# A change to a kernel

A Trainium2 kernel in raw Bass. Each change is traced through the code before it is run; then its result is given, and at the end why.

## The inputs

The reference program's inputs, by name, type and shape:

~~~text
r_dense: float32 [2048, 13]
r_sparse: int32 [2048, 26]
L0_rec_tables: float32 [26, 1250, 32]
L0_rec_lin_sparse_w: float32 [26, 1250]
L0_rec_lin_dense_w: float32 [13]
L0_rec_conv1_w: float32 [128, 676]
L0_rec_conv1_b: float32 [128]
L0_rec_conv2_w: float32 [128, 1664]
L0_rec_conv2_b: float32 [128]
L0_rec_cin_w: float32 [128, 1]
L0_rec_cin_b: float32 [1]
L0_rec_W1: float32 [845, 1024]
L0_rec_b1: float32 [1024]
L0_rec_W2: float32 [1024, 512]
L0_rec_b2: float32 [512]
L0_rec_W3: float32 [512, 256]
L0_rec_b3: float32 [256]
L0_rec_deep_w: float32 [256, 1]
L0_rec_deep_b: float32 [1]
L0_rec_bias: float32 [1]
~~~

## The kernel

This version passes the check below. Parts that the changes do not touch are left out, as marked.

~~~python
from contextlib import ExitStack
import numpy as np
import concourse.bass as bass
from concourse import mybir
F32 = mybir.dt.float32
F32R = mybir.dt.float32r
I32 = mybir.dt.int32
ALU = mybir.AluOpType
ACT = mybir.ActivationFunctionType
AX_X = mybir.AxisListType.X
P = 128
B, M, V, D, ND = 2048, 26, 1250, 32, 13
ROW = D + 1
TILES = B // P
STEP_D = 8
STEPS = D // STEP_D
Q = STEP_D // 2
COLS = STEP_D * P
CHUNK = 512
H = 64
PAIRS = M // 2
K1 = 3
NU = PAIRS + K1
F1N, F2N, F3N = 1024, 512, 256
KD = 7
DEEP_ROWS = M * ROW + ND
LAST_E = M * ROW - (KD - 1) * P
LAST_K = LAST_E + ND
GROUPS = B // CHUNK
QUARTER = P // 4
PAIR_ROWS = ((1, slice(QUARTER, 3 * QUARTER)), (0, slice(0, QUARTER)), (0, slice(3 * QUARTER, P)))
def second_of_pair(p):
    return int(QUARTER <= p < 3 * QUARTER)
ACCS = [(0, m) for m in range(F1N // P)] + [(1, m) for m in range(F2N // P)] + [(2, m) for m in range(F3N // P)]
LAYER_ROWS = (KD, F1N // P, F2N // P)
HIDDEN = (F1N + F2N) // P
assert len(ACCS) % 2 == 0
PER_GROUP = 14
PART = 16
ORDER = [3, 10, 4, 0, 7, 11, 5, 1, 8, 2, 9, 12, 6]
BY_PE = (3, 4, 7, 8, 9, 10)
assert sorted(ORDER) == list(range(PAIRS))
BY_DMA = tuple(n for n in range(PAIRS) if n not in BY_PE)
STEP_WORK = (
    ("fill", (("K", 0), ("K", 1), ("K", 2))),
    ("of_last", (9, 10, 11, 12)),
    ("fill", (("T", 0), ("D", 0), ("D", 1))),
    ("first", 0),
    ("fill", (3, 4)),
    ("of_this", (0, 1, 2)),
    ("first", 1),
    ("fill", (7, 8)),
    ("of_this", (3, 4)),
    ("fill", (9, 10)),
    ("of_this", (5, 6, 7, 8)),
)
LEFT = STEP_WORK[1][1]
SL_DEEP = 2
DEEP_PARTS = range(0, 4), range(4, KD)
SLOTS = 3
PRO_FILLS = 6
DUMPS = 2
def step_fills(sl, ahead):
    fills = [use for kind, what in STEP_WORK if kind == "fill" for use in what]
    if ahead == 0 and sl == STEPS - 1:
        fills = [use for use in fills if not is_k(use)]
    if ahead == 0 and sl >= STEPS - 2:
        fills = [use for use in fills if not is_t(use)]
    if ahead == 0 or sl != SL_DEEP:
        fills = [use for use in fills if not is_d(use)]
    return fills
def is_k(use):
    return isinstance(use, tuple) and use[0] == "K"
def is_t(use):
    return isinstance(use, tuple) and use[0] == "T"
def is_d(use):
    return isinstance(use, tuple) and use[0] == "D"
def is_product(use):
    return isinstance(use, int)
def group_of(n):
    return int(2 * ORDER[n] >= PER_GROUP)
assert all(group_of(BY_PE[i]) != group_of(BY_PE[i + 1]) for i in range(0, len(BY_PE), 2))
def fill_at(sl, use, ahead):
    return sum(len(step_fills(i, ahead)) for i in range(sl)) + step_fills(sl, ahead).index(use)
# ... lines 85 to 87 left out
    return (past + here)[len(past) + place - SLOTS]
TILE_FILLS = sum(len(step_fills(sl, 1)) for sl in range(STEPS))
assert TILE_FILLS % SLOTS == 0 and PRO_FILLS % SLOTS == 0
AHEAD = 6, 14, 20
assert AHEAD[-1] <= M
def feature_pairs():
    rows = [(k, p) for k in range(K1) for p in range(P)]
    pairs = {(0, h): (h, h) for h in range(M)}
    free = [r for r in rows if r not in pairs]
    for h in range(M):
        for m in range(h + 1, M):
            pairs[free.pop(0)] = (h, m)
    return pairs
def build(nc, table, sparse, dense_t, lin_dense, pair_a, pair_b, diag_a, diag_b, w2rows, conv1_b, conv2_b,
          cin_w, scalars, W1, b1, W2, b2, W3, b3, deep_w, select, ident_f, out):
    with ExitStack() as ctx:
        def sb(name, shape, dt=F32):
            return ctx.enter_context(nc.sbuf_tensor(name, shape, dt))
        def pb(name, shape, dt=F32):
            return ctx.enter_context(nc.psum_tensor(name, shape, dt))
        def sem(name):
            return ctx.enter_context(nc.semaphore(name))
        deep_t = sb("deep_t", [P, KD, B])
        sum1 = sb("sum1", [P, B])
        sum2 = sb("sum2", [P, B])
        lin_sum = sb("lin_sum", [P, TILES])
        idf = sb("idf", [P, P])
# ... lines 115 to 127 left out
        IDX_N = TILES * M
# ... lines 129 to 139 left out
        def sc(name, shape, dt=F32):
            return cin.enter_context(nc.sbuf_tensor(name, shape, dt))
        idx_all = sc("idx_all", [P, TILES, M], I32)
        idx_stage = sc("idx_stage", [P, M], I32)
        emb = sc("emb", [P, 2 * PER_GROUP, ROW])
        halves = sc("halves", [P, D, 2, 2, PART], F32R)
        idr = sc("idr", [P, P], F32R)
        sel = sc("sel", [P, NU, P], F32R)
        w1s = sc("w1s", [P, K1, P])
        w2s = sc("w2s", [P, PAIRS, H])
# ... lines 150 to 152 left out
        x0t = [sc(f"x0t{i}", [P, CHUNK], F32R) for i in range(STEPS)]
        xk = [sc(f"xk{i}", [P, COLS]) for i in range(2)]
        r1 = sc("r1", [P, STEPS, CHUNK])
# ... lines 156 to 166 left out
        bc = [pb(f"bc{i}", [P, COLS]) for i in range(SLOTS)]
        xn = pb("xn", [P, CHUNK])
        y2 = pb("y2", [P, CHUNK])
        x0_rows = nc.dram_tensor("x0_rows", (TILES, M * ROW, P), F32, kind="Internal").ap()
        idx_loaded = sem("idx_loaded")
        sel_loaded = sem("sel_loaded")
        w1_loaded = sem("w1_loaded")
        w2_loaded = sem("w2_loaded")
        deep_loaded = sem("deep_loaded")
# ... lines 176 to 179 left out
        w1_step = sem("w1_step")
        pads_cleared = sem("pads_cleared")
        sel_rounded = sem("sel_rounded")
        bias_summed = sem("bias_summed")
        idx_staged = sem("idx_staged")
        pool_held = sem("pool_held")
        sp_held = sem("sp_held")
        gathered = sem("gathered")
        high_made = sem("high_made")
        low_made = sem("low_made")
        lin_done = sem("lin_done")
        x0t_copied = sem("x0t_copied")
        deep_copied = sem("deep_copied")
        dumped = sem("dumped")
        spread = [sem(f"spread{i}") for i in range(len(BY_DMA))]
        filled = sem("filled")
# ... lines 196 to 200 left out
        xn_read = sem("xn_read")
        y2_read = sem("y2_read")
        r1_step = sem("r1_step")
# ... lines 204 to 215 left out
        ALL_STEPS = TILES * STEPS
        def filled_by(t, sl, use, ahead):
            return t * TILE_FILLS + (PRO_FILLS + fill_at(sl, use, ahead) + 1)
        def slot_of(sl, use, ahead):
            return fill_at(sl, use, ahead) % SLOTS
        def squared_by(s, k):
            return s * K1 + (K1 + k + 1)
        def multiplied_by(s, n):
            return s * PAIRS + (n + 1)
        def contracted_by(s, n):
            return s * PAIRS + (n + 1)
        def k_contracted_by(s, c):
            return s * 2 + (2 + c + 1)
        def product(n):
            return hp[BY_PE.index(n)] if n in BY_PE else xb[BY_DMA.index(n)]
        GATHERED = 16 * M
        FOLDS = 2
        SUMS = STEPS - 1 + FOLDS
        def part_view(i, c):
            return halves[:, c:D:2, :, i, 0:PER_GROUP].rearrange("p (s q) g m -> p s q g m", q=Q)
        def numbers(c):
            return emb[:, :, 0:D].rearrange("p (g m) (s c q) -> p c s q g m", m=PER_GROUP, c=2, q=Q)[:, c, :, :, :, :]
        def over_tiles(eng, tile):
            tile(0, True, 2)
            with eng.Fori(1, TILES - 2) as t:
                tile(t, False, 2)
            tile(TILES - 2, False, 1)
            tile(TILES - 1, False, 0)
        N_ACC = len(ACCS)
        def over_groups(eng, group):
            group(0, True, False)
            with eng.Fori(1, GROUPS - 1) as g:
                group(g, False, False)
            group(GROUPS - 1, False, True)
        X_AFTER = {F1N // P + i: range(2 * i, min(2 * i + 2, KD)) for i in range(-(-KD // 2))}
        def x_tile(k):
            return slice(0, LAST_K if k == KD - 1 else P)
        def weights_by(g, a):
            return g * (16 * N_ACC // 2) + 16 * (a // 2 + 1)
        block = ctx.enter_context(nc.Block())
        SEL_LOADED, W1_LOADED, W2_LOADED, DEEP_LOADED, END_LOADED = 48, 80, 48, 64, 112
        @block.sync
        def _(sp):
            sp.dma_start(raw_idx, sparse.rearrange("(t p) m -> p t m", p=P)).then_inc(idx_loaded, 16)
            sp.dma_start(idf[:, :], ident_f).then_inc(sel_loaded, 16)
            for i in range(2):
                half = slice(i * NU // 2, (i + 1) * NU // 2)
                sp.dma_start(hp[i][:, :].rearrange("p (u o) -> p u o", o=P), select[:, half, :]).then_inc(sel_loaded, 16)
            for dst, src in ((bias1[:, :], conv1_b.rearrange("(p o) -> p o", o=1)), (w1a, pair_a), (w1b, pair_b),
                             (da, diag_a), (db, diag_b)):
# ... lines 266 to 279 left out
            def load_weights(a):
                layer, m = ACCS[a]
                sp.dma_start(w_raw[a % 2][:, 0:LAYER_ROWS[layer], :], (W1, W2, W3)[layer][m]).then_inc(w_loaded[a % 2], 16)
            load_weights(0)
            def hold():
                sp.sem_inc(sp_held, 1)
            def dump(t):
                sp.wait_ge(deep_copied, t * 2 + 2)
                hold()
                cols = bass.ds(t * P, P)
                sp.dma_start(x0_rows[bass.ds(t, 1), 0:(KD - 1) * P, :].rearrange("t (k p) b -> p (t k) b", p=P),
                             deep_t[:, 0:KD - 1, cols]).then_inc(dumped, 16)
                sp.dma_start(x0_rows[bass.ds(t, 1), (KD - 1) * P:M * ROW, :].rearrange("t p b -> p (t b)"),
                             deep_t[0:LAST_E, KD - 1, cols]).then_inc(dumped, 16)
            def await_dump(t):
                sp.wait_ge(dumped, t * (16 * DUMPS) + 16 * DUMPS)
                hold()
            def spread_by_dma(t, sl, i):
                for f, parts in PAIR_ROWS:
                    first = (2 * ORDER[BY_DMA[i]] + f) * ROW + sl * STEP_D
                    row = x0_rows[bass.ds(t, 1), first:first + STEP_D, :].rearrange("t d b -> t (d b)")
                    sp.dma_start(xb[i][parts, :], row.to_broadcast([parts.stop - parts.start, COLS])).then_inc(spread[i], 16)
            def tile(t, is_first, ahead):
                for sl in range(STEPS):
                    s = t * STEPS + sl
                    if sl == SL_DEEP + 1 and ahead > 0:
                        dump(t + 1)
                    for i, n in enumerate(BY_DMA):
                        if not (is_first and sl == 0):
                            sp.wait_ge(contracted, contracted_by(s - 1, n))
                            hold()
                        spread_by_dma(t, sl, i)
                if ahead > 0:
                    await_dump(t + 1)
            dump(0)
            await_dump(0)
            over_tiles(sp, tile)
            sp.wait_ge(contracted, ALL_STEPS * PAIRS)
            load_weights(1)
            def deep_group(g, is_first, is_last):
                for a in range(N_ACC):
                    if not (is_last and a + 2 >= N_ACC):
# ... lines 322 to 326 left out
            sp.dma_start(out.rearrange("(g n) -> g n", n=CHUNK),
                         orow[0:32 * (GROUPS - 1) + 1:32, :]).then_inc(stored, 16)
            sp.wait_ge(stored, 16)
        @block.gpsimd
        def _(pool):
            nc.gpsimd.iota(field_base, [[0, TILES], [V, M]], base=0, channel_multiplier=0).then_inc(iota_done, 1)
            nc.gpsimd.memset(halves[:, :, :, :, :].bitcast(F32), 0.0).then_inc(pads_cleared, 1)
            nc.gpsimd.memset(emb[:, M:2 * PER_GROUP, :], 0.0).then_inc(pads_cleared, 1)
            def hold():
                pool.sem_inc(pool_held, 1)
            def stage(t):
                hold()
                nc.gpsimd.tensor_copy(idx_stage[:, :], idx_all[:, bass.ds(t, 1), :].rearrange("p a m -> p (a m)")).then_inc(idx_staged, 1)
                pool.wait_ge(idx_staged, t + 1)
                hold()
            def gather(fields):
                for m in fields:
                    nc.gpsimd.indirect_dma_start(
                        out=emb[:, m, :], out_offset=None, in_=table,
                        in_offset=bass.IndirectOffsetOnAxis(ap=idx_stage[:, m:m + 1], axis=0)).then_inc(gathered, 16)
            def make_low(t):
                pool.wait_ge(high_made, t * 2 + 2)
                for c in range(2):
                    nc.gpsimd.tensor_tensor(part_view(1, c), numbers(c), part_view(0, c), ALU.subtract).then_inc(low_made, 1)
            def add_up(t, sl, r, step, read, each, out_sum):
                s = t * STEPS + sl
                pool.wait_ge(read, s * each + each)
                if sl > 1:
                    pool.wait_ge(step, t * SUMS + (sl - 1))
                nc.gpsimd.tensor_tensor(r[:, 0, :], r[:, 0, :], r[:, sl, :], ALU.add).then_inc(step, 1)
                if sl == STEPS - 1:
                    pool.wait_ge(step, t * SUMS + (STEPS - 1))
                    nc.gpsimd.tensor_tensor(r[:, 0, 0:2 * P], r[:, 0, 0:2 * P], r[:, 0, 2 * P:4 * P], ALU.add).then_inc(step, 1)
                    pool.wait_ge(step, t * SUMS + STEPS)
                    nc.gpsimd.tensor_tensor(out_sum[:, bass.ds(t * P, P)], r[:, 0, 0:P], r[:, 0, P:2 * P], ALU.add).then_inc(step, 1)
            pool.wait_ge(idx_step, 4)
            stage(0)
            gather(range(M))
            make_low(0)
            def free_emb(t, dense_turned):
                pool.wait_ge(filled, dense_turned)
                pool.wait_ge(lin_done, t + 1)
                pool.wait_ge(low_made, t * 2 + 2)
                stage(t + 1)
            free_emb(0, 3)
            gather(range(AHEAD[2]))
            def tile(t, is_first, ahead):
                if not is_first:
                    add_up(t - 1, STEPS - 1, r2, r2_step, y2_read, 1, sum2)
                if ahead > 0:
                    gather(range(AHEAD[2], M))
                add_up(t, 1, r1, r1_step, xn_read, 2, sum1)
                if ahead > 0:
                    make_low(t + 1)
                add_up(t, 2, r1, r1_step, xn_read, 2, sum1)
                add_up(t, 1, r2, r2_step, y2_read, 1, sum2)
                if ahead > 1:
                    free_emb(t + 1, filled_by(t, SL_DEEP, ("D", 1), ahead))
                    gather(range(AHEAD[0]))
                add_up(t, 3, r1, r1_step, xn_read, 2, sum1)
                if ahead > 1:
                    gather(range(AHEAD[0], AHEAD[1]))
                add_up(t, 2, r2, r2_step, y2_read, 1, sum2)
                if ahead > 1:
                    gather(range(AHEAD[1], AHEAD[2]))
            over_tiles(pool, tile)
            add_up(TILES - 1, STEPS - 1, r2, r2_step, y2_read, 1, sum2)
        @block.vector
        def _(dve):
# ... lines 396 to 419 left out
            def sum_linear(t):
                dve.wait_ge(gathered, t * GATHERED + GATHERED)
                nc.vector.tensor_reduce(lin_sum[:, bass.ds(t, 1)], emb[:, 0:M, D], AX_X, ALU.add).then_inc(lin_done, 1)
            sum_linear(0)
            def tile(t, is_first, ahead):
                for sl in range(STEPS):
                    s = t * STEPS + sl
                    start = is_first and sl == 0
                    for n in range(PAIRS):
                        if n == 0:
                            dve.wait_ge(xk_made, s * 2 + 2)
                        if n in BY_PE:
                            dve.wait_ge(filled, filled_by(t, sl, n, ahead))
                            if not start:
                                dve.wait_ge(contracted, contracted_by(s - 1, n))
                            x = bc[slot_of(sl, n, ahead)]
                        else:
                            i = BY_DMA.index(n)
                            dve.wait_ge(spread[i], s * (16 * len(PAIR_ROWS)) + 16 * len(PAIR_ROWS))
                            x = xb[i]
                        nc.vector.tensor_tensor(product(n)[:, :], x[:, :], xk[sl % 2][:, :], ALU.mult).then_inc(multiplied, 1)
                        if n == 8 and sl == 1 and ahead > 0:
                            sum_linear(t + 1)
            over_tiles(dve, tile)
            def lower_x(g, k):
                dve.wait_ge(x_high, g * KD + (k + 1))
                rows = x_tile(k)
                nc.vector.tensor_tensor(x_lo[rows, k, :], deep_t[rows, k, bass.ds(g * CHUNK, CHUNK)], x_hi[rows, k, :],
                                        ALU.subtract).then_inc(x_low, 1)
# ... lines 449 to 468 left out
            over_groups(dve, deep_group)
        @block.tensor
        def _(pe):
            def turn_x0(slot, sl):
                for q in range(Q):
                    d = sl * STEP_D + 2 * q
                    last = nc.tensor.matmul(bc[slot][:, q * P:(q + 1) * P],
                                            halves[:, d:d + 2, :, :, :].rearrange("p c g i m -> p (c g i m)"),
                                            idr[:, :], start=True, stop=True)
                last.then_inc(filled, 1)
            def turn_deep(slot, ks):
                rows = emb[:, 0:M, :].rearrange("p m e -> p (m e)")
                for at, k in enumerate(ks):
                    n = min(P, M * ROW - k * P)
                    last = nc.tensor.transpose(bc[slot][0:n, at * P:(at + 1) * P], rows[:, k * P:k * P + n], idf[:, :])
                last.then_inc(filled, 1)
            def spread_pair(n, slot, x):
                for c in range(2):
                    first = H * c + (H // 2) * group_of(n)
                    rows = slice(first, first + H // 2)
                    last = nc.tensor.matmul(bc[slot][:, c * CHUNK:(c + 1) * CHUNK], sel[rows, ORDER[n], :], x[rows, :],
                                            start=True, stop=True)
                last.then_inc(filled, 1)
            def spread_sum(k, slot, x):
                for c in range(2):
                    rows = slice(H * c, H * c + H)
                    last = nc.tensor.matmul(bc[slot][:, c * CHUNK:(c + 1) * CHUNK], sel[rows, PAIRS + k, :], x[rows, :],
                                            start=True, stop=True)
                last.then_inc(filled, 1)
# ... lines 498 to 508 left out
            def slot_free(t, sl, use, is_first, ahead):
# ... lines 510 to 515 left out
                if is_product(held):
                    pe.wait_ge(multiplied, multiplied_by(s, held))
                elif is_k(held):
                    pe.wait_ge(squared, squared_by(s, held[1]))
                elif is_t(held):
                    pe.wait_ge(x0t_copied, s + 3)
                else:
                    pe.wait_ge(deep_copied, t * 2 + (3 + held[1]))
            def fill(t, sl, use, ahead):
                slot = slot_of(sl, use, ahead)
                s = t * STEPS + sl
                if is_product(use):
                    spread_pair(use, slot, x0t[sl])
                elif is_k(use):
                    if use[1] == 0:
                        pe.wait_ge(x0t_copied, s + 2)
                    spread_sum(use[1], slot, x0t[(sl + 1) % STEPS])
                elif is_t(use):
                    if sl == 2:
                        pe.wait_ge(low_made, t * 2 + 4)
                    turn_x0(slot, (sl + 2) % STEPS)
                else:
                    turn_deep(slot, DEEP_PARTS[use[1]])
            pe.wait_ge(sel_rounded, 3)
            pe.wait_ge(low_made, 2)
            turn_x0(0, 0)
            turn_x0(1, 1)
            turn_deep(2, range(KD))
            for k in range(K1):
                pe.wait_ge(x0t_copied, min(k + 1, 2))
                if k == 2:
                    pe.wait_ge(deep_copied, 2)
                spread_sum(k, k, x0t[0])
            pe.wait_ge(w1_step, 7)
            pe.wait_ge(squared, K1)
            contract_k(0)
# ... lines 552 to 555 left out
            def tile(t, is_first, ahead):
                for sl in range(STEPS):
                    s = t * STEPS + sl
                    start = is_first and sl == 0
                    final = ahead == 0 and sl == STEPS - 1
                    there = step_fills(sl, ahead)
                    for kind, what in STEP_WORK:
                        if kind == "fill":
                            uses = [use for use in what if use in there]
                            for use in uses:
                                if is_product(use):
                                    slot_free(t, sl, use, is_first, ahead)
                            for use in uses:
                                if not is_product(use):
                                    slot_free(t, sl, use, is_first, ahead)
                                fill(t, sl, use, ahead)
                        elif kind == "of_last" and not start:
                            for n in what:
                                pe.wait_ge(multiplied, multiplied_by(s - 1, n))
                                contract(n)
                        elif kind == "of_this":
                            if what[0] == 0 and not start:
                                pe.wait_ge(y2_read, s)
                            for n in what:
                                pe.wait_ge(multiplied, multiplied_by(s, n))
                                contract(n)
                        elif kind == "first" and not final:
                            if what == 0:
                                pe.wait_ge(squared, squared_by(s, K1 - 1))
                            pe.wait_ge(xn_read, s * 2 + (2 + what))
                            contract_k(what)
                    if final:
                        for n in LEFT:
                            pe.wait_ge(multiplied, multiplied_by(s, n))
                            contract(n)
# ... lines 591 to 628 left out
            for c in range(CHUNK // P):
                for g in range(GROUPS):
                    t = g * (CHUNK // P) + c
                    last = nc.tensor.matmul(xn[32 * g:32 * g + 1, c * P:(c + 1) * P], lin_sum[:, t:t + 1], idf[:, :],
                                            start=False, stop=True, skip_group_check=True)
            last.then_inc(out_ready, 1)
        @block.scalar
        def _(act):
            act.wait_ge(sel_loaded, SEL_LOADED)
            nc.scalar.activation(idr[:, :], idf[:, :], ACT.Copy).then_inc(sel_rounded, 1)
            for i in range(2):
                half = slice(i * NU // 2, (i + 1) * NU // 2)
                nc.scalar.activation(sel[:, half, :], hp[i][:, :].rearrange("p (u o) -> p u o", o=P), ACT.Copy).then_inc(sel_rounded, 1)
            act.wait_ge(w1_loaded, W1_LOADED)
            nc.scalar.activation(xk[0][:, 0:1], bias1[:, :], ACT.Sigmoid)
            def make_high(t):
                act.wait_ge(gathered, t * GATHERED + GATHERED)
                for c in range(2):
                    nc.scalar.activation(part_view(0, c), numbers(c), ACT.Copy).then_inc(high_made, 1)
            def copy_x0(slot, sl):
                nc.scalar.activation(x0t[sl][:, :], bc[slot][:, 0:CHUNK], ACT.Copy).then_inc(x0t_copied, 1)
            def copy_deep(slot, t, ks, at):
                cols = bass.ds(t * P, P)
                src = bc[slot][:, at * P:(at + len(ks)) * P].rearrange("p (k b) -> p k b", b=P)
                return nc.scalar.activation(deep_t[:, ks[0]:ks[-1] + 1, cols], src, ACT.Copy)
            def copy_deep_last(slot, t, at):
                cols = bass.ds(t * P, P)
                nc.scalar.activation(deep_t[0:LAST_E, KD - 1, cols], bc[slot][0:LAST_E, at * P:(at + 1) * P],
                                     ACT.Copy).then_inc(deep_copied, 1)
            def square(k, slot):
                nc.scalar.activation(sq[k][:, :], bc[slot][:, :], ACT.Square).then_inc(squared, 1)
            def read_xn(slot, sl, c):
                cols = slice(c * CHUNK, (c + 1) * CHUNK)
                nc.scalar.activation(xk[slot][0:H, cols], xn[0:H, :], ACT.Sigmoid, bias=bias1[0:H, :])
                nc.scalar.activation(xk[slot][H:P, cols], xn[0:H, :], ACT.Sigmoid, bias=bias1[0:H, :]).then_inc(xk_made, 1)
                nc.scalar.activation(r1[H * c:H * c + H, sl, :], xn[H:P, :], ACT.Sigmoid, bias=bias1[H:P, :]).then_inc(xn_read, 1)
            def read_y2(s, sl):
                act.wait_ge(contracted, s * PAIRS + PAIRS)
                nc.scalar.activation(r2[:, sl, :], y2[:, :], ACT.Sigmoid, bias=bias2[:, :]).then_inc(y2_read, 1)
            act.wait_ge(pads_cleared, 2)
            make_high(0)
            for i in range(2):
                act.wait_ge(filled, i + 1)
                copy_x0(i, i)
            act.wait_ge(filled, 3)
            act.wait_ge(w1_step, 7)
            copy_deep(2, 0, range(KD - 1), 0).then_inc(deep_copied, 1)
            copy_deep_last(2, 0, KD - 1)
            for k in range(K1):
                act.wait_ge(filled, 3 + k + 1)
                square(k, k)
            for c in range(2):
# ... lines 681 to 683 left out
            def tile(t, is_first, ahead):
                for sl in range(STEPS):
                    s = t * STEPS + sl
                    start = is_first and sl == 0
                    there = step_fills(sl, ahead)
                    for kind, what in STEP_WORK:
                        if kind == "fill":
                            for use in what:
                                if is_k(use) and use in there:
                                    act.wait_ge(filled, filled_by(t, sl, use, ahead))
                                    act.wait_ge(k_contracted, k_contracted_by(s - 1, 1))
                                    square(use[1], slot_of(sl, use, ahead))
                                if is_t(use) and use in there:
                                    act.wait_ge(filled, filled_by(t, sl, use, ahead))
                                    copy_x0(slot_of(sl, use, ahead), (sl + 2) % STEPS)
                                if is_d(use) and use in there:
                                    act.wait_ge(filled, filled_by(t, sl, use, ahead))
                                    if use[1] == 0:
                                        copy_deep(slot_of(sl, use, ahead), t + 1, DEEP_PARTS[0], 0).then_inc(deep_copied, 1)
                                    else:
                                        copy_deep(slot_of(sl, use, ahead), t + 1, DEEP_PARTS[1][:-1], 0)
                                        copy_deep_last(slot_of(sl, use, ahead), t + 1, KD - 1 - DEEP_PARTS[1][0])
                        elif kind == "of_last" and not start:
                            if sl == 1 and not is_first:
                                act.wait_ge(r2_step, t * SUMS)
                            read_y2(s - 1, (sl - 1) % STEPS)
                        elif kind == "first" and ("K", 0) in there:
                            act.wait_ge(k_contracted, k_contracted_by(s, what))
                            if what == 0:
                                act.wait_ge(multiplied, s * PAIRS + 1)
                                if sl == STEPS - 1:
                                    act.wait_ge(r1_step, (t + 1) * SUMS)
                            read_xn((sl + 1) % 2, (sl + 1) % STEPS, what)
                            if what == 1 and sl == 1 and ahead > 0:
                                make_high(t + 1)
            over_tiles(act, tile)
            def upper_x(g, k):
                rows = x_tile(k)
                nc.scalar.activation(x_hi[rows, k, :], deep_t[rows, k, bass.ds(g * CHUNK, CHUNK)],
                                     ACT.Copy).then_inc(x_high, 1)
# ... lines 724 to 761 left out
def kernel(r_dense, r_sparse, L0_rec_tables, L0_rec_lin_sparse_w, L0_rec_lin_dense_w, L0_rec_conv1_w,
# ... lines 763 to 770 left out
    w1t = np.concatenate([conv1.T, np.zeros((1, P), np.float32)])
    row_a = np.full((P, K1), M * M)
    row_b = np.full((P, K1), M * M)
    select = np.zeros((2, 2, 2, PART, NU, P), np.float32)
    for (k, p), (h, m) in feature_pairs().items():
        row_a[p, k] = h * M + m
        if m != h:
            row_b[p, k] = m * M + h
        for field in (h, m):
            select[:, field // PER_GROUP, :, field % PER_GROUP, PAIRS + k, p] = 1
    for j in range(PAIRS):
        for p in range(P):
            field = 2 * j + second_of_pair(p)
            select[:, field // PER_GROUP, :, field % PER_GROUP, j, p] = 1
    by_field = conv1.reshape(P, M, M)
    by_pair = f(L0_rec_conv2_w)[H:].reshape(H, H, PAIRS, 2)
    w2 = np.stack([by_pair[:, p % H, :, second_of_pair(p)].T for p in range(P)])
# ... lines 788 to 790 left out
    def by_tile(w):
        return w.reshape(-1, P, w.shape[1] // P, P).transpose(2, 1, 0, 3)
    ins = {
# ... lines 794 to 798 left out
        "scalars": np.tile(np.concatenate([f(L0_rec_cin_b), f(L0_rec_deep_b), f(L0_rec_bias)]), (P, 1)),
        "W1": by_tile(deep1), "b1": f(L0_rec_b1).reshape(-1, P).T, "W2": by_tile(f(L0_rec_W2)), "b2": f(L0_rec_b2).reshape(-1, P).T, "W3": by_tile(f(L0_rec_W3)),
        "b3": f(L0_rec_b3).reshape(-1, P).T, "deep_w": f(L0_rec_deep_w).reshape(-1, P).T,
        "select": select.reshape(P, NU, P), "ident_f": np.eye(P, dtype=np.float32),
    }
    nc = _bacc.Bacc("TRN2", target_bir_lowering=False, num_devices=1)
    arrays, args = {}, []
    for name, a in ins.items():
        a = np.ascontiguousarray(a)
        arrays[name] = a
        args.append(nc.dram_tensor(name, a.shape, _mybir.dt.from_np(a.dtype), kind="ExternalInput").ap())
    args.append(nc.dram_tensor("result", (B,), _mybir.dt.float32, kind="ExternalOutput").ap())
# ... lines 811 to 814 left out
~~~

## The check

Each version is built for the chip and then run in the instruction-level simulator with its race detector on. The run must end, and the outputs must be finite and agree with the reference within bounds. A version can fail by a data race, a semaphore race, a deadlock, NaN or inf, wrong values, a read of memory that it has not written, or a refusal by the build. The simulator fills memory that was never written with NaN and refuses most reads of bytes that still belong to an earlier tile. The race detector takes semaphore waits and drains, with what follows from them, as order. Queue order serves between TensorE's matmuls and transposes, except in the row-tile case below; on another engine it does not order a compute instruction's write after an earlier compute instruction's read, whatever the distance. It also counts as data races, when nothing orders them, two engines on one PSUM bank and 32-partition quadrant, reads included; two matmuls from different row tiles of one tiling mode into one bank and quadrant; and two Pool instructions in which different Q7 cores both read or both write the same 16 partitions, the cores being counted from each operand's start partition. A wait on an engine's compute instruction covers its earlier compute instructions. Most reads of SBUF or PSUM bytes last written under another tensor's name are refused, padding included.

## Change 1, to the kernel above

~~~diff
--- before.py
+++ after.py
@@ -35,28 +35,26 @@
 LAYER_ROWS = (KD, F1N // P, F2N // P)
 HIDDEN = (F1N + F2N) // P
 assert len(ACCS) % 2 == 0
-PER_GROUP = 14
-PART = 16
-ORDER = [3, 10, 4, 0, 7, 11, 5, 1, 8, 2, 9, 12, 6]
-BY_PE = (3, 4, 7, 8, 9, 10)
+PER_GROUP = 16
+ORDER = [0, 1, 2, 3, 8, 4, 5, 9, 6, 7, 10, 11, 12]
+BY_PE = (3, 4, 6, 7, 9, 10)
 assert sorted(ORDER) == list(range(PAIRS))
 BY_DMA = tuple(n for n in range(PAIRS) if n not in BY_PE)
 STEP_WORK = (
     ("fill", (("K", 0), ("K", 1), ("K", 2))),
-    ("of_last", (9, 10, 11, 12)),
-    ("fill", (("T", 0), ("D", 0), ("D", 1))),
+    ("of_last", (8, 9, 10, 11, 12)),
+    ("fill", (("D", 0), ("D", 1), ("D", 2))),
+    ("fill", (3, 4)),
     ("first", 0),
-    ("fill", (3, 4)),
     ("of_this", (0, 1, 2)),
+    ("fill", (6, 7)),
     ("first", 1),
-    ("fill", (7, 8)),
-    ("of_this", (3, 4)),
     ("fill", (9, 10)),
-    ("of_this", (5, 6, 7, 8)),
+    ("of_this", (3, 4, 5, 6, 7)),
 )
 LEFT = STEP_WORK[1][1]
-SL_DEEP = 2
-DEEP_PARTS = range(0, 4), range(4, KD)
+SL_DEEP = 1
+DEEP_PARTS = range(0, 3), range(3, 5), range(5, KD)
 SLOTS = 3
 PRO_FILLS = 6
 DUMPS = 2
@@ -64,15 +62,11 @@
     fills = [use for kind, what in STEP_WORK if kind == "fill" for use in what]
     if ahead == 0 and sl == STEPS - 1:
         fills = [use for use in fills if not is_k(use)]
-    if ahead == 0 and sl >= STEPS - 2:
-        fills = [use for use in fills if not is_t(use)]
     if ahead == 0 or sl != SL_DEEP:
         fills = [use for use in fills if not is_d(use)]
     return fills
 def is_k(use):
     return isinstance(use, tuple) and use[0] == "K"
-def is_t(use):
-    return isinstance(use, tuple) and use[0] == "T"
 def is_d(use):
     return isinstance(use, tuple) and use[0] == "D"
 def is_product(use):
@@ -88,8 +82,9 @@
     return (past + here)[len(past) + place - SLOTS]
 TILE_FILLS = sum(len(step_fills(sl, 1)) for sl in range(STEPS))
 assert TILE_FILLS % SLOTS == 0 and PRO_FILLS % SLOTS == 0
-AHEAD = 6, 14, 20
+AHEAD = 6, 15, 23
 assert AHEAD[-1] <= M
+ROW_LOADS = 4
 def feature_pairs():
     rows = [(k, p) for k in range(K1) for p in range(P)]
     pairs = {(0, h): (h, h) for h in range(M)}
@@ -99,7 +94,7 @@
             pairs[free.pop(0)] = (h, m)
     return pairs
 def build(nc, table, sparse, dense_t, lin_dense, pair_a, pair_b, diag_a, diag_b, w2rows, conv1_b, conv2_b,
-          cin_w, scalars, W1, b1, W2, b2, W3, b3, deep_w, select, ident_f, out):
+          cin_w, scalars, W1, b1, W2, b2, W3, b3, deep_w, select, low_rows, ident_f, out):
     with ExitStack() as ctx:
         def sb(name, shape, dt=F32):
             return ctx.enter_context(nc.sbuf_tensor(name, shape, dt))
@@ -141,9 +136,11 @@
             return cin.enter_context(nc.sbuf_tensor(name, shape, dt))
         idx_all = sc("idx_all", [P, TILES, M], I32)
         idx_stage = sc("idx_stage", [P, M], I32)
-        emb = sc("emb", [P, 2 * PER_GROUP, ROW])
-        halves = sc("halves", [P, D, 2, 2, PART], F32R)
-        idr = sc("idr", [P, P], F32R)
+        emb = sc("emb", [P, M, ROW])
+        low_of = sc("low_of", [P, 1])
+        x0_raw = [sc(f"x0_raw{i}", [P, CHUNK]) for i in range(2)]
+        x0_high = sc("x0_high", [P, CHUNK], F32R)
+        x0_less = sc("x0_less", [P, CHUNK])
         sel = sc("sel", [P, NU, P], F32R)
         w1s = sc("w1s", [P, K1, P])
         w2s = sc("w2s", [P, PAIRS, H])
@@ -169,6 +166,7 @@
         y2 = pb("y2", [P, CHUNK])
         x0_rows = nc.dram_tensor("x0_rows", (TILES, M * ROW, P), F32, kind="Internal").ap()
         idx_loaded = sem("idx_loaded")
+        ident_loaded = sem("ident_loaded")
         sel_loaded = sem("sel_loaded")
         w1_loaded = sem("w1_loaded")
         w2_loaded = sem("w2_loaded")
@@ -185,10 +183,10 @@
         pool_held = sem("pool_held")
         sp_held = sem("sp_held")
         gathered = sem("gathered")
-        high_made = sem("high_made")
-        low_made = sem("low_made")
         lin_done = sem("lin_done")
-        x0t_copied = sem("x0t_copied")
+        x0_loaded = [sem(f"x0_loaded{i}") for i in range(2)]
+        x0_rounded = sem("x0_rounded")
+        x0t_made = sem("x0t_made")
         deep_copied = sem("deep_copied")
         dumped = sem("dumped")
         spread = [sem(f"spread{i}") for i in range(len(BY_DMA))]
@@ -229,12 +227,9 @@
         def product(n):
             return hp[BY_PE.index(n)] if n in BY_PE else xb[BY_DMA.index(n)]
         GATHERED = 16 * M
+        DEEP_N = len(DEEP_PARTS)
         FOLDS = 2
         SUMS = STEPS - 1 + FOLDS
-        def part_view(i, c):
-            return halves[:, c:D:2, :, i, 0:PER_GROUP].rearrange("p (s q) g m -> p s q g m", q=Q)
-        def numbers(c):
-            return emb[:, :, 0:D].rearrange("p (g m) (s c q) -> p c s q g m", m=PER_GROUP, c=2, q=Q)[:, c, :, :, :, :]
         def over_tiles(eng, tile):
             tile(0, True, 2)
             with eng.Fori(1, TILES - 2) as t:
@@ -253,11 +248,12 @@
         def weights_by(g, a):
             return g * (16 * N_ACC // 2) + 16 * (a // 2 + 1)
         block = ctx.enter_context(nc.Block())
-        SEL_LOADED, W1_LOADED, W2_LOADED, DEEP_LOADED, END_LOADED = 48, 80, 48, 64, 112
+        IDENT_LOADED, SEL_LOADED, W1_LOADED, W2_LOADED, DEEP_LOADED, END_LOADED = 32, 32, 80, 48, 64, 112
         @block.sync
         def _(sp):
             sp.dma_start(raw_idx, sparse.rearrange("(t p) m -> p t m", p=P)).then_inc(idx_loaded, 16)
-            sp.dma_start(idf[:, :], ident_f).then_inc(sel_loaded, 16)
+            sp.dma_start(idf[:, :], ident_f).then_inc(ident_loaded, 16)
+            sp.dma_start(low_of[:, :], low_rows).then_inc(ident_loaded, 16)
             for i in range(2):
                 half = slice(i * NU // 2, (i + 1) * NU // 2)
                 sp.dma_start(hp[i][:, :].rearrange("p (u o) -> p u o", o=P), select[:, half, :]).then_inc(sel_loaded, 16)
@@ -284,7 +280,7 @@
             def hold():
                 sp.sem_inc(sp_held, 1)
             def dump(t):
-                sp.wait_ge(deep_copied, t * 2 + 2)
+                sp.wait_ge(deep_copied, t * DEEP_N + DEEP_N)
                 hold()
                 cols = bass.ds(t * P, P)
                 sp.dma_start(x0_rows[bass.ds(t, 1), 0:(KD - 1) * P, :].rearrange("t (k p) b -> p (t k) b", p=P),
@@ -294,6 +290,14 @@
             def await_dump(t):
                 sp.wait_ge(dumped, t * (16 * DUMPS) + 16 * DUMPS)
                 hold()
+            def load_rows(t, sl):
+                for c in range(2):
+                    first = sl * STEP_D + c * Q
+                    rows = x0_rows[bass.ds(t, 1), :, :].rearrange("t (m e) b -> (t m) e b", e=ROW)
+                    src = rows[:, first:first + Q, :].rearrange("m d b -> m (d b)")
+                    for half in range(2):
+                        start = H * c + half
+                        sp.dma_start(x0_raw[sl % 2][start:start + 2 * M:2, :], src).then_inc(x0_loaded[sl % 2], 16)
             def spread_by_dma(t, sl, i):
                 for f, parts in PAIR_ROWS:
                     first = (2 * ORDER[BY_DMA[i]] + f) * ROW + sl * STEP_D
@@ -302,17 +306,24 @@
             def tile(t, is_first, ahead):
                 for sl in range(STEPS):
                     s = t * STEPS + sl
-                    if sl == SL_DEEP + 1 and ahead > 0:
-                        dump(t + 1)
                     for i, n in enumerate(BY_DMA):
                         if not (is_first and sl == 0):
                             sp.wait_ge(contracted, contracted_by(s - 1, n))
                             hold()
                         spread_by_dma(t, sl, i)
-                if ahead > 0:
-                    await_dump(t + 1)
+                    if sl == SL_DEEP + 1 and ahead > 0:
+                        await_dump(t + 1)
+                    if sl < 2 or ahead > 0:
+                        sp.wait_ge(x0t_made, s + 1)
+                        hold()
+                        load_rows(t + (sl + 2) // STEPS, (sl + 2) % STEPS)
+                    if sl == SL_DEEP and ahead > 0:
+                        dump(t + 1)
             dump(0)
             await_dump(0)
+            sp.wait_ge(pads_cleared, 2)
+            for sl in range(2):
+                load_rows(0, sl)
             over_tiles(sp, tile)
             sp.wait_ge(contracted, ALL_STEPS * PAIRS)
             load_weights(1)
@@ -330,8 +341,8 @@
         @block.gpsimd
         def _(pool):
             nc.gpsimd.iota(field_base, [[0, TILES], [V, M]], base=0, channel_multiplier=0).then_inc(iota_done, 1)
-            nc.gpsimd.memset(halves[:, :, :, :, :].bitcast(F32), 0.0).then_inc(pads_cleared, 1)
-            nc.gpsimd.memset(emb[:, M:2 * PER_GROUP, :], 0.0).then_inc(pads_cleared, 1)
+            for x in x0_raw:
+                nc.gpsimd.memset(x[:, :], 0.0).then_inc(pads_cleared, 1)
             def hold():
                 pool.sem_inc(pool_held, 1)
             def stage(t):
@@ -344,10 +355,9 @@
                     nc.gpsimd.indirect_dma_start(
                         out=emb[:, m, :], out_offset=None, in_=table,
                         in_offset=bass.IndirectOffsetOnAxis(ap=idx_stage[:, m:m + 1], axis=0)).then_inc(gathered, 16)
-            def make_low(t):
-                pool.wait_ge(high_made, t * 2 + 2)
-                for c in range(2):
-                    nc.gpsimd.tensor_tensor(part_view(1, c), numbers(c), part_view(0, c), ALU.subtract).then_inc(low_made, 1)
+            def make_x0t(s, sl):
+                pool.wait_ge(x0_rounded, s + 1)
+                nc.gpsimd.tensor_tensor(x0t[sl][:, :], x0_high[:, :], x0_less[:, :], ALU.add).then_inc(x0t_made, 1)
             def add_up(t, sl, r, step, read, each, out_sum):
                 s = t * STEPS + sl
                 pool.wait_ge(read, s * each + each)
@@ -362,30 +372,40 @@
             pool.wait_ge(idx_step, 4)
             stage(0)
             gather(range(M))
-            make_low(0)
             def free_emb(t, dense_turned):
                 pool.wait_ge(filled, dense_turned)
                 pool.wait_ge(lin_done, t + 1)
-                pool.wait_ge(low_made, t * 2 + 2)
                 stage(t + 1)
-            free_emb(0, 3)
+            for sl in range(2):
+                make_x0t(sl, sl)
+            free_emb(0, DEEP_N)
             gather(range(AHEAD[2]))
             def tile(t, is_first, ahead):
+                def next_x0t(sl):
+                    s = t * STEPS + sl
+                    if sl >= 2:
+                        pool.wait_ge(filled, filled_by(t, sl - 2, BY_PE[-1], ahead))
+                    elif not is_first:
+                        pool.wait_ge(filled, filled_by(t - 1, sl + 2, BY_PE[-1], 1))
+                    if sl < 2 or ahead > 0:
+                        make_x0t(s + 2, (sl + 2) % STEPS)
+                if ahead > 0:
+                    gather(range(AHEAD[2], M))
                 if not is_first:
                     add_up(t - 1, STEPS - 1, r2, r2_step, y2_read, 1, sum2)
-                if ahead > 0:
-                    gather(range(AHEAD[2], M))
+                next_x0t(0)
                 add_up(t, 1, r1, r1_step, xn_read, 2, sum1)
-                if ahead > 0:
-                    make_low(t + 1)
+                next_x0t(1)
+                if ahead > 1:
+                    free_emb(t + 1, filled_by(t, SL_DEEP, ("D", DEEP_N - 1), ahead))
+                    gather(range(AHEAD[0]))
                 add_up(t, 2, r1, r1_step, xn_read, 2, sum1)
                 add_up(t, 1, r2, r2_step, y2_read, 1, sum2)
-                if ahead > 1:
-                    free_emb(t + 1, filled_by(t, SL_DEEP, ("D", 1), ahead))
-                    gather(range(AHEAD[0]))
-                add_up(t, 3, r1, r1_step, xn_read, 2, sum1)
+                next_x0t(2)
                 if ahead > 1:
                     gather(range(AHEAD[0], AHEAD[1]))
+                add_up(t, 3, r1, r1_step, xn_read, 2, sum1)
+                next_x0t(3)
                 add_up(t, 2, r2, r2_step, y2_read, 1, sum2)
                 if ahead > 1:
                     gather(range(AHEAD[1], AHEAD[2]))
@@ -438,7 +458,7 @@
                             dve.wait_ge(spread[i], s * (16 * len(PAIR_ROWS)) + 16 * len(PAIR_ROWS))
                             x = xb[i]
                         nc.vector.tensor_tensor(product(n)[:, :], x[:, :], xk[sl % 2][:, :], ALU.mult).then_inc(multiplied, 1)
-                        if n == 8 and sl == 1 and ahead > 0:
+                        if n == 3 and sl == SL_DEEP and ahead > 0:
                             sum_linear(t + 1)
             over_tiles(dve, tile)
             def lower_x(g, k):
@@ -469,15 +489,8 @@
             over_groups(dve, deep_group)
         @block.tensor
         def _(pe):
-            def turn_x0(slot, sl):
-                for q in range(Q):
-                    d = sl * STEP_D + 2 * q
-                    last = nc.tensor.matmul(bc[slot][:, q * P:(q + 1) * P],
-                                            halves[:, d:d + 2, :, :, :].rearrange("p c g i m -> p (c g i m)"),
-                                            idr[:, :], start=True, stop=True)
-                last.then_inc(filled, 1)
             def turn_deep(slot, ks):
-                rows = emb[:, 0:M, :].rearrange("p m e -> p (m e)")
+                rows = emb[:, :, :].rearrange("p m e -> p (m e)")
                 for at, k in enumerate(ks):
                     n = min(P, M * ROW - k * P)
                     last = nc.tensor.transpose(bc[slot][0:n, at * P:(at + 1) * P], rows[:, k * P:k * P + n], idf[:, :])
@@ -517,10 +530,8 @@
                     pe.wait_ge(multiplied, multiplied_by(s, held))
                 elif is_k(held):
                     pe.wait_ge(squared, squared_by(s, held[1]))
-                elif is_t(held):
-                    pe.wait_ge(x0t_copied, s + 3)
                 else:
-                    pe.wait_ge(deep_copied, t * 2 + (3 + held[1]))
+                    pe.wait_ge(deep_copied, t * DEEP_N + (DEEP_N + held[1] + 1))
             def fill(t, sl, use, ahead):
                 slot = slot_of(sl, use, ahead)
                 s = t * STEPS + sl
@@ -528,23 +539,20 @@
                     spread_pair(use, slot, x0t[sl])
                 elif is_k(use):
                     if use[1] == 0:
-                        pe.wait_ge(x0t_copied, s + 2)
+                        pe.wait_ge(x0t_made, s + 2)
                     spread_sum(use[1], slot, x0t[(sl + 1) % STEPS])
-                elif is_t(use):
-                    if sl == 2:
-                        pe.wait_ge(low_made, t * 2 + 4)
-                    turn_x0(slot, (sl + 2) % STEPS)
                 else:
+                    if use[1] == 0:
+                        pe.wait_ge(gathered, t * GATHERED + 2 * GATHERED)
                     turn_deep(slot, DEEP_PARTS[use[1]])
-            pe.wait_ge(sel_rounded, 3)
-            pe.wait_ge(low_made, 2)
-            turn_x0(0, 0)
-            turn_x0(1, 1)
-            turn_deep(2, range(KD))
+            pe.wait_ge(ident_loaded, IDENT_LOADED)
+            pe.wait_ge(gathered, GATHERED)
+            for i, ks in enumerate(DEEP_PARTS):
+                turn_deep(i, ks)
+            pe.wait_ge(sel_rounded, 2)
+            pe.wait_ge(x0t_made, 1)
             for k in range(K1):
-                pe.wait_ge(x0t_copied, min(k + 1, 2))
-                if k == 2:
-                    pe.wait_ge(deep_copied, 2)
+                pe.wait_ge(deep_copied, k + 1)
                 spread_sum(k, k, x0t[0])
             pe.wait_ge(w1_step, 7)
             pe.wait_ge(squared, K1)
@@ -635,18 +643,18 @@
         @block.scalar
         def _(act):
             act.wait_ge(sel_loaded, SEL_LOADED)
-            nc.scalar.activation(idr[:, :], idf[:, :], ACT.Copy).then_inc(sel_rounded, 1)
             for i in range(2):
                 half = slice(i * NU // 2, (i + 1) * NU // 2)
                 nc.scalar.activation(sel[:, half, :], hp[i][:, :].rearrange("p (u o) -> p u o", o=P), ACT.Copy).then_inc(sel_rounded, 1)
             act.wait_ge(w1_loaded, W1_LOADED)
             nc.scalar.activation(xk[0][:, 0:1], bias1[:, :], ACT.Sigmoid)
-            def make_high(t):
-                act.wait_ge(gathered, t * GATHERED + GATHERED)
-                for c in range(2):
-                    nc.scalar.activation(part_view(0, c), numbers(c), ACT.Copy).then_inc(high_made, 1)
-            def copy_x0(slot, sl):
-                nc.scalar.activation(x0t[sl][:, :], bc[slot][:, 0:CHUNK], ACT.Copy).then_inc(x0t_copied, 1)
+            def round_x0(t, sl, is_first=False):
+                s = t * STEPS + sl
+                act.wait_ge(x0_loaded[sl % 2], (t * (STEPS // 2) + (sl // 2 + 1)) * (16 * ROW_LOADS))
+                if not is_first:
+                    act.wait_ge(x0t_made, s)
+                nc.scalar.activation(x0_high[:, :], x0_raw[sl % 2][:, :], ACT.Copy)
+                nc.scalar.activation(x0_less[:, :], x0_raw[sl % 2][:, :], ACT.Copy, scale=low_of[:, :]).then_inc(x0_rounded, 1)
             def copy_deep(slot, t, ks, at):
                 cols = bass.ds(t * P, P)
                 src = bc[slot][:, at * P:(at + len(ks)) * P].rearrange("p (k b) -> p k b", b=P)
@@ -655,6 +663,13 @@
                 cols = bass.ds(t * P, P)
                 nc.scalar.activation(deep_t[0:LAST_E, KD - 1, cols], bc[slot][0:LAST_E, at * P:(at + 1) * P],
                                      ACT.Copy).then_inc(deep_copied, 1)
+            def turned_deep(slot, t, part):
+                ks = DEEP_PARTS[part]
+                if part < DEEP_N - 1:
+                    copy_deep(slot, t, ks, 0).then_inc(deep_copied, 1)
+                else:
+                    copy_deep(slot, t, ks[:-1], 0)
+                    copy_deep_last(slot, t, len(ks) - 1)
             def square(k, slot):
                 nc.scalar.activation(sq[k][:, :], bc[slot][:, :], ACT.Square).then_inc(squared, 1)
             def read_xn(slot, sl, c):
@@ -665,15 +680,13 @@
             def read_y2(s, sl):
                 act.wait_ge(contracted, s * PAIRS + PAIRS)
                 nc.scalar.activation(r2[:, sl, :], y2[:, :], ACT.Sigmoid, bias=bias2[:, :]).then_inc(y2_read, 1)
-            act.wait_ge(pads_cleared, 2)
-            make_high(0)
-            for i in range(2):
+            act.wait_ge(ident_loaded, IDENT_LOADED)
+            act.wait_ge(w1_step, 7)
+            for i in range(DEEP_N):
                 act.wait_ge(filled, i + 1)
-                copy_x0(i, i)
-            act.wait_ge(filled, 3)
-            act.wait_ge(w1_step, 7)
-            copy_deep(2, 0, range(KD - 1), 0).then_inc(deep_copied, 1)
-            copy_deep_last(2, 0, KD - 1)
+                turned_deep(i, 0, i)
+            round_x0(0, 0, True)
+            round_x0(0, 1)
             for k in range(K1):
                 act.wait_ge(filled, 3 + k + 1)
                 square(k, k)
@@ -693,16 +706,9 @@
                                     act.wait_ge(filled, filled_by(t, sl, use, ahead))
                                     act.wait_ge(k_contracted, k_contracted_by(s - 1, 1))
                                     square(use[1], slot_of(sl, use, ahead))
-                                if is_t(use) and use in there:
-                                    act.wait_ge(filled, filled_by(t, sl, use, ahead))
-                                    copy_x0(slot_of(sl, use, ahead), (sl + 2) % STEPS)
                                 if is_d(use) and use in there:
                                     act.wait_ge(filled, filled_by(t, sl, use, ahead))
-                                    if use[1] == 0:
-                                        copy_deep(slot_of(sl, use, ahead), t + 1, DEEP_PARTS[0], 0).then_inc(deep_copied, 1)
-                                    else:
-                                        copy_deep(slot_of(sl, use, ahead), t + 1, DEEP_PARTS[1][:-1], 0)
-                                        copy_deep_last(slot_of(sl, use, ahead), t + 1, KD - 1 - DEEP_PARTS[1][0])
+                                    turned_deep(slot_of(sl, use, ahead), t + 1, use[1])
                         elif kind == "of_last" and not start:
                             if sl == 1 and not is_first:
                                 act.wait_ge(r2_step, t * SUMS)
@@ -714,8 +720,8 @@
                                 if sl == STEPS - 1:
                                     act.wait_ge(r1_step, (t + 1) * SUMS)
                             read_xn((sl + 1) % 2, (sl + 1) % STEPS, what)
-                            if what == 1 and sl == 1 and ahead > 0:
-                                make_high(t + 1)
+                            if what == 0 and (sl < 2 or ahead > 0):
+                                round_x0(t + (sl + 2) // STEPS, (sl + 2) % STEPS)
             over_tiles(act, tile)
             def upper_x(g, k):
                 rows = x_tile(k)
@@ -771,17 +777,17 @@
     w1t = np.concatenate([conv1.T, np.zeros((1, P), np.float32)])
     row_a = np.full((P, K1), M * M)
     row_b = np.full((P, K1), M * M)
-    select = np.zeros((2, 2, 2, PART, NU, P), np.float32)
+    select = np.zeros((2, 2, PER_GROUP, 2, NU, P), np.float32)
     for (k, p), (h, m) in feature_pairs().items():
         row_a[p, k] = h * M + m
         if m != h:
             row_b[p, k] = m * M + h
         for field in (h, m):
-            select[:, field // PER_GROUP, :, field % PER_GROUP, PAIRS + k, p] = 1
+            select[:, field // PER_GROUP, field % PER_GROUP, :, PAIRS + k, p] = (1, -1)
     for j in range(PAIRS):
         for p in range(P):
             field = 2 * j + second_of_pair(p)
-            select[:, field // PER_GROUP, :, field % PER_GROUP, j, p] = 1
+            select[:, field // PER_GROUP, field % PER_GROUP, :, j, p] = (1, -1)
     by_field = conv1.reshape(P, M, M)
     by_pair = f(L0_rec_conv2_w)[H:].reshape(H, H, PAIRS, 2)
     w2 = np.stack([by_pair[:, p % H, :, second_of_pair(p)].T for p in range(P)])
@@ -799,7 +805,8 @@
         "scalars": np.tile(np.concatenate([f(L0_rec_cin_b), f(L0_rec_deep_b), f(L0_rec_bias)]), (P, 1)),
         "W1": by_tile(deep1), "b1": f(L0_rec_b1).reshape(-1, P).T, "W2": by_tile(f(L0_rec_W2)), "b2": f(L0_rec_b2).reshape(-1, P).T, "W3": by_tile(f(L0_rec_W3)),
         "b3": f(L0_rec_b3).reshape(-1, P).T, "deep_w": f(L0_rec_deep_w).reshape(-1, P).T,
-        "select": select.reshape(P, NU, P), "ident_f": np.eye(P, dtype=np.float32),
+        "select": select.reshape(P, NU, P), "low_rows": np.tile(np.float32([[0], [-1]]), (P // 2, 1)),
+        "ident_f": np.eye(P, dtype=np.float32),
     }
     nc = _bacc.Bacc("TRN2", target_bir_lowering=False, num_devices=1)
     arrays, args = {}, []
~~~

### Trace

1. The hunks in order.
 - Constants: PER_GROUP 16, new `ORDER`, `BY_PE`, `STEP_WORK`; `SL_DEEP` 1; three `DEEP_PARTS`. The "T" fills go.
 - `AHEAD` becomes 6, 15, 23; `ROW_LOADS` is 4.
 - SBUF: `halves`, `idr` and the pad fields of `emb` go; `low_of`, two `x0_raw`, `x0_high` and `x0_less` come.
 - Semaphores: `high_made`, `low_made`, `x0t_copied` go; `ident_loaded`, `x0_loaded[2]`, `x0_rounded`, `x0t_made` come.
 - SP: `load_rows` reads `x0_rows` back into `x0_raw`; the dump moves.
 - Pool: clears `x0_raw`, `make_x0t` writes `x0t`; gathers are reordered.
 - DVE: `sum_linear` moves to n == 3 of step 1.
 - PE: no `turn_x0`; three deep turns in the prologue.
 - ACT: `round_x0`, `turned_deep`.
 - Host: `select` interleaved with signs, `low_rows` added.

2. Partition layout. `start = H * c + half` with `start:start + 2 * M:2` puts field m at 64c + 2m + half, ending at 64 + 1 + 50 = 115. `select` of shape (2, 2, 16, 2, ...) flattens to 64c + 32g + 2f + half, the same row, since 32g + 2f = 2·field. The group of pair j is 2j // 16, and `group_of` tests `2 * ORDER[n] >= 16`. BY_PE pairs give ORDER 3/8, 5/9, 7/10: groups 0/1 each time, so the assert holds. The partition step is in dim 0, where the Trainium skill says partitions come from.

3. Values. Even rows: `low_of` 0, so x0t = high + 0. Odd rows: x0t = high − x, selected with −1, which gives x − high. The sum is high + low, as before. Pad rows 52..63 are zero in both operands. `first = sl * STEP_D + c * Q` makes column q·128 + b hold d = 8sl + 4c + q, matching the c-th 512 columns of `spread_pair` and the (d b) row of `spread_by_dma`. The regrouping `(t m)` has strides 858·128 = 26·33·128, so it is regular.

4. Operands. The scale is a [128,1] SBUF operand, which the Trainium skill's ScalarE page allows for an ACTIVATE. `x0t` is written as F32R by a Pool `tensor_tensor` with F32R and F32 inputs, all in SBUF from partition 0, so each core keeps its 16 partitions. SBUF: added 4096 + 2048 + 2048 + 4; removed 8192 + 512 + 264. It shrinks.

5. Fill counts. Plain step: K0..2, 3, 4, 6, 7, 9, 10 = 9; step 1 has 12. A tile has 39, divisible by 3; the prologue has 3 turns + 3 K = 6. In step 1, D0..2 take slots 0..2 held by the K fills; products 3, 4, 6 take the slots held by D0, D1, D2, waiting `t * DEEP_N + (DEEP_N + held[1] + 1)` = 3(t+1) + part + 1, exactly that part's count. Products 7, 9, 10 wait for multiplied 3, 4, 6. The printed tail of `slot_free` agrees; its head is left out.

6. Do deep copies read the right columns? The last part is (5, 6): `copy_deep` takes column block 0 for k = 5, `copy_deep_last` at 1 takes k = 6, with 858 − 768 = 90 rows turned and 90 read. The increment sits on the later ACT instruction, which covers the earlier one. In the prologue `deep_copied >= k + 1` frees slot k before `spread_sum`.

7. Can `x0_raw` be overwritten early? SP waits `x0t_made, s + 1` before loading step s+2 into the same buffer. That increment follows `x0_rounded >= s + 1`, which sits on the second ACT read. The memset precedes the first load by `sp.wait_ge(pads_cleared, 2)`. Each load adds 4·16 = 64; ACT waits (2t + sl//2 + 1)·64, and the next load on that semaphore starts only after that wait, so different loads cannot mix in one count.

8. `x0_high` and `x0_less`: `round_x0` for step s waits `x0t_made, s`, so Pool has read the earlier pair. The prologue's second call waits for 1. Closed for first, middle and last tiles.

9. `x0t` reuse. Step s+2 overwrites the tile of step s−2, last read by product 10 of step s−2 (`spread_sum` read it a step earlier). Pool waits `filled_by(t, sl - 2, BY_PE[-1], ahead)`, or `filled_by(t - 1, sl + 2, ..., 1)` at sl 0 and 1; tile 0 with ahead 2 has the same fills as ahead 1. PE reads step s+1 only after `x0t_made, s + 2`.

10. `emb`. Gathers for t+2 follow D2's fill and `lin_done` t+2. DVE raises that after its full gather wait and its reduce. D0 waits `(t + 2) * GATHERED`, tile t+1 complete. `stage` rewrites `idx_stage` after the same wait, so no gather still reads it. The later increments of `gathered` also come after both waiters.

11. `x0_rows`. Dump t+1 is issued after step 1 (three `deep_copied` parts); `await_dump` in step 2 precedes `load_rows(t + 1, 0)`. Tile t+1's spreads come later still. Step 1's own load of (t, 3) is issued before the dump waits, so it is not held by it.

12. Deadlock in steady state? ACT in step s blocks in `round_x0` for step s+2. That needs SP past its spreads: contracted(s−1, 12), which PE does in `of_last` before `first` 0. At sl 2 the dump needs `deep_copied`, from ACT's step 1. It also needs `x0t_made` s+2, from Pool's `next_x0t(sl - 1)`.
 - ACT step 1: Pool first needs y2_read 4t, given in step 0.
 - ACT step 2: Pool needs xn_read 8t + 4, given in step 0.
 - ACT step 3: Pool needs D2, `lin_done` (DVE step 1), xn_read of step 1 and y2_read 4t + 2, read in step 2's `of_last`.
 - ACT step 3 also waits `r1_step` (t + 1)·5; `add_up(t, 3, r1)` now stands before `next_x0t(3)`, so Pool is not waiting for ACT's step-3 rounding first.
 - Next step 0: `next_x0t(3)` needs only step 3's rounding.

13. PE against DVE: fill (6, 7) needs multiplied 3, whose fill is earlier; fill (9, 10) needs 6, with 5 by DMA after contracted(s−1, 5). The K fills need 7, 9, 10; product 8's DMA waits contracted(s−1, 8), done in `of_last`. No circle appears.

14. First and last trips. Prologue: PE turns, ACT copies, SP dumps 0 and loads two steps, ACT rounds, Pool makes two `x0t`, PE spreads K. Each waits only on the one before; `w1_step`'s producer is left out. In the last tile SP, ACT and Pool all test sl < 2 for the remaining two steps, and `LEFT` is (8..12), so 0..7 and 8..12 cover all 13 products.

15. Removed waits. `sel_rounded` drops to 2 increments with PE waiting for 2; `sel_loaded` is 32 for two DMAs; `idf` and `low_of` are guarded by `ident_loaded` 32 on PE and ACT. The later overlay of freed tensors shifts by under 1 KiB; its lines are left out and decide nothing here.

16. Row tiles. The two halves of a spread go to the two banks of a slot; a bank's next writer from another row tile passes `slot_free`, a wait on the reader. The riskiest new access is Pool's overwrite of `x0t`, closed by `pool.wait_ge(filled, filled_by(t, sl - 2, BY_PE[-1], ahead))`. No fault follows from the printed lines; a pass is expected, with the unseen overlay as the remaining risk.

Verdict before the run: it passes the check (chance of passing: 82 in 100).

### Result

The version passed the check. It also gave the right result on a Trainium2 chip.

## Why change 1 passed

A near version failed with a semaphore race:

~~~text
SemaphoreRace: Activation (I-5603) waits for semaphore $120 x0_loaded >= 64, which can be met by SP (I-84) (incremented it to 16), SP (I-85) (incremented it to 32), SP (I-86) (incremented it to 48), SP (I-87) (incremented it to 64) and also by SP (I-88) (incremented it to 80), SP (I-89) (incremented it to 96), SP (I-90) (incremented it to 112), SP (I-91) (incremented it to 128): on hardware the wait may pass after either.
~~~

From that version to this one:

~~~diff
--- before.py
+++ after.py
@@ -185,5 +185,5 @@
         gathered = sem("gathered")
         lin_done = sem("lin_done")
-        x0_loaded = sem("x0_loaded")
+        x0_loaded = [sem(f"x0_loaded{i}") for i in range(2)]
         x0_rounded = sem("x0_rounded")
         x0t_made = sem("x0t_made")
@@ -298,5 +298,5 @@
                     for half in range(2):
                         start = H * c + half
-                        sp.dma_start(x0_raw[sl % 2][start:start + 2 * M:2, :], src).then_inc(x0_loaded, 16)
+                        sp.dma_start(x0_raw[sl % 2][start:start + 2 * M:2, :], src).then_inc(x0_loaded[sl % 2], 16)
             def spread_by_dma(t, sl, i):
                 for f, parts in PAIR_ROWS:
@@ -649,6 +649,7 @@
             act.wait_ge(w1_loaded, W1_LOADED)
             nc.scalar.activation(xk[0][:, 0:1], bias1[:, :], ACT.Sigmoid)
-            def round_x0(s, sl, is_first=False):
-                act.wait_ge(x0_loaded, s * (16 * ROW_LOADS) + 16 * ROW_LOADS)
+            def round_x0(t, sl, is_first=False):
+                s = t * STEPS + sl
+                act.wait_ge(x0_loaded[sl % 2], (t * (STEPS // 2) + (sl // 2 + 1)) * (16 * ROW_LOADS))
                 if not is_first:
                     act.wait_ge(x0t_made, s)
@@ -686,5 +687,5 @@
                 turned_deep(i, 0, i)
             round_x0(0, 0, True)
-            round_x0(1, 1)
+            round_x0(0, 1)
             for k in range(K1):
                 act.wait_ge(filled, 3 + k + 1)
@@ -721,5 +722,5 @@
                             read_xn((sl + 1) % 2, (sl + 1) % STEPS, what)
                             if what == 0 and (sl < 2 or ahead > 0):
-                                round_x0(s + 2, sl % 2)
+                                round_x0(t + (sl + 2) // STEPS, (sl + 2) % STEPS)
             over_tiles(act, tile)
             def upper_x(g, k):
~~~

The place most easily broken is the prologue of loads. `for sl in range(2): load_rows(0, sl)` issues eight DMAs with no wait between them for a load to be consumed. Four fill `x0_raw[0]`, each adding 16, and four fill `x0_raw[1]`.

In the near version all eight raised the one `x0_loaded`. The message shows I-84 to I-87 taking it to 64 and I-88 to I-91 to 128, while Activation I-5603 waits for 64. Increments from the second load can help meet that wait, so it does not prove that the first buffer has landed.

What keeps this version right is `.then_inc(x0_loaded[sl % 2], 16)` together with the wait on `x0_loaded[sl % 2]` for `(t * (STEPS // 2) + (sl // 2 + 1)) * (16 * ROW_LOADS)`. Each semaphore then has at most one load, worth 64, in flight. The next load into that buffer, for step s + 2, is issued only after `sp.wait_ge(x0t_made, s + 1)`. That count follows `x0_rounded`, hence the ACT wait on the earlier load.

The deciding rule is in the message and also in the Trainium skill's DMA page: two DMAs in flight on one semaphore can fill each other's count, so each in-flight slot needs its own. An early read of `x0_raw[0]` on a chip by the near version: not run.

The trace in hindsight. The forecast was right. Step 7 decided it: 4·16 = 64 per load, one semaphore per buffer, and the next load held behind `x0t_made`. The near version failed for want of the second of these.

Step 12 is false at "`next_x0t(3)` needs only step 3's rounding": it also waits on `filled_by(t, 1, 10, ahead)`, a fill from step 1, so no cycle follows.

Step 14 is false at "Each waits only on the one before": `round_x0(0, 1)` waits for `x0t_made` 1, which Pool, named after ACT there, raises from the first rounding.

Steps 5 and 16 lean on the left-out head of `slot_free`, step 14 on the producer of `w1_step`, step 15 on the overlay. The pass settles these for the check, and the chip gave the right result.

To carry over. When a change loads two buffers ahead by DMA and waits for each load by itself, check that no semaphore counts two loads in flight at once: each buffer needs its own, and its next load must be ordered after the wait on the last one, or after the increments which that wait counted.
